# A change to a kernel

A Trainium2 kernel in raw Bass. Each change is traced through the code before it is run; then its result is given, and at the end why.

## The inputs

The reference program's inputs, by name, type and shape:

~~~text
L0_attn_a_x: float32 [8, 512, 128]
L0_attn_a_Wq: float32 [128, 128]
L0_attn_a_Wk: float32 [128, 128]
L0_attn_a_Wv: float32 [128, 128]
L0_attn_a_Wo: float32 [128, 128]
L0_attn_b_W_attn: float32 [384, 128]
L0_attn_b_W_out: float32 [128, 128]
L0_ffn_Ws: float32 [128, 8]
L0_ffn_bs: float32 [8]
L0_ffn_Wg: float32 [8, 128, 344]
L0_ffn_Wu: float32 [8, 128, 344]
L0_ffn_Wd: float32 [8, 344, 128]
L1_attn_a_Wk: float32 [128, 1024]
L1_attn_a_Wv: float32 [128, 1024]
L1_attn_a_Wq: float32 [128, 1024]
L1_attn_a_Wbeta: float32 [128, 16]
L1_attn_a_Wout: float32 [1024, 128]
L1_attn_b_Wq: float32 [128, 128]
L1_attn_b_Wk: float32 [128, 128]
L1_attn_b_Wv: float32 [128, 128]
L1_attn_b_Wp: float32 [128, 128]
L1_attn_b_bp: float32 [128]
L1_attn_b_rel_embed: float32 [256, 128]
L1_ffn_gate_w: float32 [8, 128]
L1_ffn_down_w: float32 [8, 64, 128]
L1_ffn_down_b: float32 [8, 64]
L1_ffn_up_w: float32 [8, 128, 64]
L1_ffn_up_b: float32 [8, 128]
~~~

## The kernel

This version passes the check below. Parts that the changes do not touch are left out, as marked.

~~~python
from contextlib import ExitStack
import concourse.bass as bass
from concourse import mybir
F32 = mybir.dt.float32
BF16 = mybir.dt.bfloat16
ACT = mybir.ActivationFunctionType
ALU = mybir.AluOpType
AX = mybir.AxisListType
P = 128
T = 512
NT = T // P
H = 16
HD = P // H
DM = 64
NC2 = H * DM // P
E = 8
EPS = 1e-5
MASKED = -1e30
Q_PART = [0, 1, 2, 0, 1, 0]
K_PART = [0, 0, 0, 1, 1, 2]
SLOTS = len(Q_PART)
KROWS = SLOTS * HD
G4 = 4
NG = H // G4
BLOCKS = [(0, 0), (0, 1), (0, 2), (0, 3), (1, 1), (1, 2), (1, 3), (3, 3), (2, 2), (2, 3)]
SLOT = {b: n for n, b in enumerate(BLOCKS)}
COLS = len(BLOCKS) * P
JOBS = [[0], [1, 3], [2]]
JOB_AT = [0, 512, 1024]
JOB_N = [512, 512, 256]
LAYERS = ["attn_a", "moe_1", "attn_b", "moe_2", "lin_attn", "adapter_1", "rel_attn", "adapter_2"]
def build(nc, a_x, a_wq, a_wk, a_wv, a_wo, b_wattn, b_wout, m_ws, m_bs, m_wg, m_wu, m_wd,
          l_wk, l_wv, l_wq, l_wbeta, l_wout, r_wq, r_wk, r_wv, r_wp, r_bp, r_rel,
          d_gate, d_dw, d_db, d_uw, d_ub, out):
    B = a_x.shape[0]
    F = m_wg.shape[2]
    FT = [(j * P, min(P, F - j * P)) for j in range((F + P - 1) // P)]
    NF = len(FT)
    BN = d_dw.shape[1]
    KD = E * BN // P
    assert (a_x.shape[1], a_x.shape[2]) == (T, P) and r_rel.shape[0] == 2 * P and 2 * BN == P
    with ExitStack() as ctx:
        def sb(name, shape, dt=F32):
            return ctx.enter_context(nc.sbuf_tensor(name, shape, dt))
        def sem(name):
            return ctx.enter_context(nc.semaphore(name))
        ident = sb("ident", [P, P])
        identb = sb("identb", [P, P], BF16)
        mask_qk = sb("mask_qk", [P, P], BF16)
        mask_kq = sb("mask_kq", [P, P], BF16)
        keep_ge = sb("keep_ge", [P, P])
        ones = sb("ones", [P, P])
        half = sb("half", [P, 1])
        spread_q = sb("spread_q", [P, 3, H // 2, 2, 8, HD], BF16)
        spread_k = sb("spread_k", [P, 3, H // 2, 2, 8, HD], BF16)
# ... lines 56 to 58 left out
        before = sb("before", [P, E, E])
# ... lines 60 to 69 left out
        wd = sb("wd", [P, E, NF, P])
        wk_l = sb("wk_l", [P, H * DM])
        wv_l = sb("wv_l", [P, H * DM])
        wq_l = sb("wq_l", [P, H * DM])
        wbeta = sb("wbeta", [P, H])
        wout_l = sb("wout_l", [P, NC2, P])
        gateT = sb("gateT", [P, E])
        downT = sb("downT", [P, KD, P])
# ... lines 78 to 85 left out
        xn = sb("xn", [P, NT, P])
        xnT = sb("xnT", [P, T])
        values = sb("values", [P, NT, H, HD + 1])
        neg_maxT = sb("neg_maxT", [P, 2, T], BF16)
        WORK = 29800
# ... lines 91 to 105 left out
        NSTAGE = 3 + 1 + 4 + 2 + KD + KD
# ... lines 107 to 120 left out
        IC = 16
# ... lines 122 to 140 left out
        tot, at = part(at, [NT])
        l_qT, at = part(0, [NC2, T])
        l_kT, at = part(at, [NC2, T])
        l_k, at = part(at, [NT, H * DM])
        l_v, at = part(at, [NT, H * DM])
        l_vk, at = part(at, [NT, H * DM])
        l_sq, at = part(at, [2, T])
        l_sqk, at = part(at, [2, 512])
        l_wt, at = part(at, [2, 2, NT, P])
        l_st, at = part(at, [2, NT - 1, P])
        l_tmp, at = part(at, [2, NT, P])
        l_beta, at = part(at, [NT, H])
        l_ssum, at = part(at, [2, NT, H])
        l_rec, at = part(at, [2, NT, H])
        l_inv, at = part(at, [2, NT, H])
# ... lines 156 to 170 left out
        psum = ctx.enter_context(nc.psum_tensor("banks", [P, 8, 512], F32))
        def bank(n):
            return psum[:, n, :]
# ... lines 174 to 245 left out
        l_pq = sem("lin_qk_products")
        l_pn = sem("lin_kv_products")
        l_qk = sem("lin_qk_columns")
        l_kv = sem("lin_kv_rows")
        l_sqr = sem("lin_squares")
        l_ss = sem("lin_square_sums")
        l_sqks = sem("lin_key_squares")
        l_ssk = sem("lin_key_square_sums")
        l_ssc = sem("lin_square_sums_copied")
        l_norm = sem("lin_norms")
# ... lines 256 to 285 left out
        CONSTS = 6 + 2 * SLOTS + 3 + 4
        ROW_JOBS = [(3, 2, 0), (2, 3, 0), (0, 3, 3 * P), (1, 4, 0)]
# ... lines 288 to 305 left out
        lin_loads = [
            (wk_l[:, :], l_wk), (wv_l[:, :], l_wv), (wq_l[:, :], l_wq), (wbeta[:, :], l_wbeta),
            (wout_l[:, :, :], l_wout.rearrange("(c p) d -> p c d", p=P)),
        ]
# ... lines 310 to 320 left out
            def turn(b, last):
                if not last:
                    sp.wait_ge(x_done, 2)
                    sp.dma_start(x_next[:, :, :], x_rows[b + 1]).then_inc(x_in, 16)
                sp.wait_ge(x_done, 16)
                sp.dma_start(out_rows[b], x[:, :, :]).then_inc(x_out, 16)
                sp.wait_ge(ended, 4)
                sp.sem_clear(turn_sems)
                sp.nop().then_inc(started, 1)
                sp.wait_ge(x_out, 16 * b + 16)
                if not last:
                    sp.nop().then_inc(x_free, 1)
            with sp.Fori(0, B - 1) as b:
                turn(b, False)
            turn(B - 1, True)
        def pool_norm(eng, n):
            for t in range(NT):
                eng.wait_ge(normed, 12 * n + (5, 8, 11, 12)[t])
                eng.tensor_tensor(rstd[:, t:t + 1], rstd[:, t:t + 1], half[:, 0:1],
                                  ALU.pow).then_inc(rstd_ok, 1)
        def mask_q(eng, c, n):
            src = q_parts[:, n, 0:T].rearrange("p (t i) -> p i t", t=NT)[:, IC * c:IC * c + IC, :]
            return eng.tensor_tensor(q_masked[c % 2][:, n, :, :].rearrange("p i (t h) -> p i t h", t=NT),
                                     src.unsqueeze(3).to_broadcast([P, IC, NT, H]),
                                     head_of[:, :].unsqueeze(1).unsqueeze(1).to_broadcast([P, IC, NT, H]),
                                     ALU.mult)
        def pool_rel(eng):
            def mask(c):
                if c % 2 == 0:
                    return
                if c == 1:
                    eng.wait_ge(r_shift, 1)
                    eng.wait_ge(a_lo, 6)
                else:
                    eng.wait_ge(r_rel_ok, 2 * (IC // 8) * (c - 1))
                mask_q(eng, c, 1).then_inc(r_qmp, 1)
            mask(1)
            for c in range(P // IC):
                if c + 2 < P // IC:
                    mask(c + 2)
                eng.wait_ge(r_even, IC // 8 * (c + 1))
                for b in (0, 4, 7, 8):
                    v = sc[:, :, b, IC * c:IC * c + IC]
                    eng.affine_select(out=v, in_=v, compare_op=ALU.is_gt, fill=0.0, base=IC * c,
                                      pattern=[[0, H], [1, IC]],
                                      channel_multiplier=-1).then_inc(r_diag, 1)
        def pool_lin(eng):
            eng.wait_ge(xnT_ok, 5)
            eng.memset(l_st[:, :, :, :], 0.0).then_inc(l_zero, 1)
            for i in range(NC2):
                t, c = i // 2, i % 2
                eng.wait_ge(l_kv, i + 1)
                if i >= 2:
                    eng.wait_ge(l_ssk, i - 1)
                k = l_k[:, t, 512 * c:512 * c + 512]
                eng.tensor_tensor(l_sqk[:, i % 2, :], k, k, ALU.mult).then_inc(l_sqks, 1)
            eng.wait_ge(l_bok, 1)
            for c in range(NC2 + 2):
                if c < NC2:
                    eng.wait_ge(l_vks, c + 1)
                    v = l_v[:, :, P * c:P * c + P].rearrange("p t (r d) -> p t r d", r=2)
                    eng.tensor_tensor(v, v, l_beta[:, :, 2 * c:2 * c + 2].unsqueeze(3)
                                      .to_broadcast([P, NT, 2, DM]), ALU.mult).then_inc(l_bv, 1)
                if c >= 2:
                    eng.wait_ge(l_ts, c - 1)
                    eng.wait_ge(l_bv, c - 1)
                    v = l_v[:, :, P * (c - 2):P * (c - 1)]
                    eng.tensor_tensor(v, v, l_tmp[:, c % 2, :, :], ALU.add).then_inc(l_os, 1)
        @block.gpsimd
        def _(eng):
            zeros = [ident, identb, mask_qk, mask_kq, spread_q, spread_k, pick_max, neg_maxT]
            for z in zeros:
                eng.memset(z[...], 0.0).then_inc(zeroed, 1)
            for o in (keep_ge, head_of, pair_of, before, ones):
                eng.memset(o[...], 1.0).then_inc(zeroed, 1)
            eng.memset(half[:, :], -0.5).then_inc(zeroed, 1)
            eng.memset(values[:, :, :, HD:HD + 1], 1.0).then_inc(zeroed, 1)
            eng.wait_ge(zeroed, len(zeros) + 7)
            for m in (ident, identb):
                eng.affine_select(out=m[:, :], in_=m[:, :], compare_op=ALU.not_equal, fill=1.0, base=0,
                                  pattern=[[-1, P]], channel_multiplier=1).then_inc(const, 1)
            eng.affine_select(out=mask_qk[:, :], in_=mask_qk[:, :], compare_op=ALU.is_ge, fill=MASKED, base=0,
                              pattern=[[-1, P]], channel_multiplier=1).then_inc(const, 1)
            eng.affine_select(out=mask_kq[:, :], in_=mask_kq[:, :], compare_op=ALU.is_ge, fill=MASKED, base=0,
                              pattern=[[1, P]], channel_multiplier=-1).then_inc(const, 1)
            eng.affine_select(out=keep_ge[:, :], in_=keep_ge[:, :], compare_op=ALU.is_ge, fill=0.0, base=0,
                              pattern=[[-1, P]], channel_multiplier=1).then_inc(const, 1)
            eng.affine_select(out=before[:, :, :], in_=before[:, :, :], compare_op=ALU.is_gt, fill=0.0, base=0,
                              pattern=[[1, E], [-1, E]], channel_multiplier=0).then_inc(const, 1)
            n_const = 6
            for spread, of_slot in ((spread_q, Q_PART), (spread_k, K_PART)):
                for slot, x_part in enumerate(of_slot):
                    v = spread[:, x_part, :, :, slot, :]
                    eng.affine_select(out=v, in_=v, compare_op=ALU.not_equal, fill=1.0, base=0,
                                      pattern=[[-16, H // 2], [-8, 2], [-1, HD]],
                                      channel_multiplier=1).then_inc(const, 1)
                    n_const += 1
            for p3 in range(3):
                eng.wait_ge(const, n_const)
                eng.affine_select(out=pick_max[:, :, :], in_=pick_max[:, :, :], compare_op=ALU.not_equal,
                                  fill=1.0, base=-G4 * p3, pattern=[[-1, G4], [0, P]],
                                  channel_multiplier=1).then_inc(const, 1)
                n_const += 1
            for tab, n, width in ((head_of, H, HD), (pair_of, 2, DM)):
                eng.affine_select(out=tab[:, :], in_=tab[:, :], compare_op=ALU.is_ge, fill=0.0, base=0,
                                  pattern=[[-width, n]], channel_multiplier=1).then_inc(const, 1)
# ... lines 427 to 445 left out
        def spread_job(w, at):
            return 4 * (at // 2) + 2 * w + at % 2
        def wait_stacked(eng, n, w, at):
            if w == 0:
                eng.wait_ge(a_qst, H // 2 * n + at + 1)
            elif at < 2:
                eng.wait_ge(a_kst, 2 * n + at + 1)
            else:
                eng.wait_ge(a_ksa, (H // 2 - 2) * n + at - 1)
        def spread_bank(n, i):
            return (4 if n == 2 else 3) + i % 4
        def act_norm(eng, n):
            half_T = T // 2
            for i in range(2):
                eng.wait_ge(xn_T, 2 * n + i + 1)
                cols = slice(half_T * i, half_T * i + half_T)
                m = eng.activation(xnT[:, cols], bank(6 + i)[:, cols], ACT.Copy)
            m.then_inc(xnT_ok, 1)
        def act_parts(eng, n, scale):
            eng.wait_ge(a_proj, 3 * n + 1)
            eng.activation(qk_part(0, 0), bank(0), ACT.Copy, scale=scale).then_inc(a_hi, 1)
            eng.wait_ge(a_proj, 3 * n + 2)
            eng.activation(qk_part(1, 0), bank(1), ACT.Copy).then_inc(a_hi, 1)
            for w in range(2):
                eng.wait_ge(a_res, 2 * n + w + 1)
                eng.activation(qk_part(w, 1), res[:, w, :], ACT.Copy).then_inc(a_mid, 1)
        def act_stack(eng, n, w, at):
            i = spread_job(w, at)
            eng.wait_ge(a_spread, H * n + i + 1)
            eng.activation((q_st, k_st)[w][:, at, :], bank(spread_bank(n, i)),
                           ACT.Copy).then_inc((a_qst, a_ksa)[w], 1)
        def group_columns(eng, n, G, bk):
            eng.wait_ge(a_pv, H * n + G4 * (G + 1))
            if G >= 1:
                eng.wait_ge(a_rows, NG * n + G)
            eng.activation(xnT[:, :], bank(bk), ACT.Copy).then_inc(a_cols, 1)
        def act_attn(eng, n, scale):
            act_parts(eng, n, scale)
# ... lines 484 to 489 left out
            def max_rows(G):
                eng.wait_ge(a_maxT, NG * n + G + 1)
                if G >= 2:
                    eng.wait_ge(a_s2, 3 * (H * n + G4 * (G - 1)))
                eng.activation(neg_maxT[0:3 * G4, G % 2, :], bank(6 + G % 2)[0:3 * G4, 0:T // 2].bitcast(BF16),
                               ACT.Copy).then_inc(a_mrow, 1)
# ... lines 496 to 508 left out
            eng.wait_ge(a_oT, n + 1)
            eng.activation(xnT[:, :], bank(0), ACT.Copy).then_inc(a_oTs, 1)
        def act_moe(eng, n):
            eng.wait_ge(m_lgd, n + 1)
            eng.activation(ex[:, :, :], lgd[:, :, :], ACT.Exp).then_inc(m_ex, 1)
            for i in range(E * NF):
                w = FT[i % NF][1]
                eng.wait_ge(m_g, E * NF * n + i + 1)
                if i >= 2:
                    eng.wait_ge(m_h, E * NF * n + i - 1)
                eng.activation(silu[0:w, i % 2, :], bank(i % 2)[0:w, :], ACT.Silu).then_inc(m_silu, 1)
        def act_lin(eng):
            eng.wait_ge(l_bz, 1)
            eng.activation(l_beta[:, :, :], bank(6)[:, 0:NT * H].rearrange("p (t h) -> p t h", t=NT),
                           ACT.Exp, scale=-1.0).then_inc(l_be, 1)
            for i in range(2 * NC2):
                dst = (l_qT, l_kT)[i % 2][:, i // 2, :]
                eng.wait_ge(l_pq, i + 1)
                eng.activation(dst, bank(i % 2), ACT.Copy).then_inc(l_qk, 1)
                if i % 2 == 0:
                    eng.wait_ge(l_qk, i + 1)
                    if i >= 4:
                        eng.wait_ge(l_ss, i // 2 - 1)
                    eng.activation(l_sq[:, i // 2 % 2, :], dst, ACT.Square).then_inc(l_sqr, 1)
            eng.wait_ge(l_ssc, 1)
            eng.activation(l_inv[:, :, :, :], l_ssum[:, :, :, :], ACT.Sqrt).then_inc(l_norm, 1)
            def columns(c):
                eng.wait_ge(l_oT, c + 1)
                eng.activation(l_kT[:, c, :], bank(6 + c % 2), ACT.Copy).then_inc(l_oTs, 1)
            for c in range(NC2):
                eng.wait_ge(l_stp, c + 1)
                if c >= 2:
# ... lines 541 to 543 left out
                for r in range(2):
                    own = slice(DM * r, DM * r + DM)
                    i = eng.activation(l_st[own, c % 2, :, own],
                                       bank(2 + c % 2)[own, 0:(NT - 1) * P].rearrange("p (u d) -> p u d", d=P)[:, :, own],
                                       ACT.Copy)
                i.then_inc(l_sts, 1)
                if c >= 2:
                    columns(c - 2)
            columns(NC2 - 2)
            columns(NC2 - 1)
        def act_adapter(eng, n):
            eng.wait_ge(d_lgs, n + 1)
            eng.activation(d_ex[:, :], d_lg[:, :], ACT.Exp, bias=d_negm[:, 0:1],
                           accum_out=d_z[:, 0:1]).then_inc(d_exs, 1)
            for k in range(KD):
                eng.wait_ge(d_dn, KD * n + k + 1)
                eng.activation(d_hid[:, k, :], bank(k), ACT.Gelu, bias=down_b[:, k:k + 1]).then_inc(d_hs, 1)
            eng.wait_ge(d_wTp, n + 1)
            eng.activation(d_wT[0:E, :], bank(5)[0:E, 0:P], ACT.Copy).then_inc(d_wTs, 1)
        def act_rel(eng):
# ... lines 564 to 581 left out
            def exps(h):
                at = {0: 0, 1: P, 2: 3 * P, 3: 6 * P}
                if h >= 2:
                    eng.wait_ge(r_pT, 3 * (h - 1))
                for n, (t, bk, col) in enumerate(ROW_JOBS):
                    eng.wait_ge(r_max, 4 * h + (3 if n == 1 else n + 1))
                    eng.activation(r_prob[:, h % 2, at[t]:at[t] + (t + 1) * P],
                                   bank(bk)[:, col:col + (t + 1) * P], ACT.Exp,
                                   bias=r_neg_max[:, h % 2, t:t + 1]).then_inc(r_p, 1)
            def columns(h):
                for j in range(2):
                    eng.wait_ge(r_pT, 3 * h + j + 1)
                    if h >= 2:
                        eng.wait_ge(a_pv, 2 * H + h - 1)
                    eng.activation(r_probT[:, h % 2, JOB_AT[j]:JOB_AT[j] + JOB_N[j]],
                                   bank(5 + (3 * h + j) % 2)[:, 0:JOB_N[j]], ACT.Copy).then_inc(r_pTa, 1)
# ... lines 598 to 605 left out
            eng.wait_ge(a_oT, 3)
            eng.activation(xnT[:, :], bank(0), ACT.Copy).then_inc(a_oTs, 1)
        @block.scalar
        def _(eng):
# ... lines 610 to 629 left out
        def pe_norm(eng, n):
            for t in range(NT):
                eng.wait_ge(xn_ok, 4 * n + t + 1)
                m = eng.transpose(bank(6 + t // 2)[:, P * t:P * t + P], xn[:, t, :], ident[:, :])
                if t % 2 == 1:
                    m.then_inc(xn_T, 1)
        def pe_project(eng, n, w):
            eng.wait_ge(xnT_ok, (0, 2, 6)[n] + 1)
            eng.matmul(bank(0), w[:, 0, :], xnT[:, :], start=True, stop=True).then_inc(a_proj, 1)
            eng.matmul(bank(1), w[:, 1, :], xnT[:, :], start=True, stop=True).then_inc(a_proj, 1)
            for t in range(NT):
                m = eng.matmul(bank(2)[:, P * t:P * t + P], xnT[:, P * t:P * t + P], w[:, 2, :],
                               start=True, stop=True)
            m.then_inc(a_proj, 1)
# ... lines 644 to 657 left out
        def weigh_columns(eng, bk, h, p_cols):
            row = 32 * (h % G4)
            for s in range(NT):
                at = P * SLOT[(s, s)]
                m = eng.matmul(bank(bk)[row:row + HD + 1, P * s:T], values[:, s, h, :],
                               p_cols[:, h % 2, at:at + T - P * s], start=(s == 0), stop=(s == NT - 1))
            m.then_inc(a_pv, 1)
        def group_rows(eng, n, G, bk):
            eng.wait_ge(a_cols, NG * n + G + 1)
            for t in range(NT):
                m = eng.transpose(bank(bk)[:, P * t:P * t + P], xnT[:, P * t:P * t + P], ident[:, :])
            m.then_inc(a_rows, 1)
        def pe_out(eng, n, w, bias):
            eng.wait_ge(a_o, NG * (n + 1))
            for t in range(NT):
                m = eng.transpose(bank(0)[:, P * t:P * t + P], xn[:, t, :], ident[:, :])
            m.then_inc(a_oT, 1)
            eng.wait_ge(a_oTs, n + 1)
            for t in range(NT):
                o = bank(1 + t // 2)[:, P * (t % 2):P * (t % 2) + P]
                m = eng.matmul(o, xnT[:, P * t:P * t + P], w[:, 3, :], start=True, stop=bias is None)
                if bias is not None:
                    m = eng.matmul(o, ones[0:1, 0:P], bias, start=False, stop=True)
                if t % 2 == 1:
                    m.then_inc(a_y, 1)
        def rows_of(G):
            return ([[(hh, 3, 0)] for hh in range(G4)] + [[(hh, 2, 0)] for hh in range(G4)] +
                    [[(r, t, 0), (r + 2, t, (t + 1) * P)] for t in (1, 0) for r in range(2)])
        NROW = len(rows_of(0))
        AHEAD = 7
        def stacked(st, h, cols):
            r = h % 2
            return st[64 * r:64 * r + KROWS, h // 2, cols]
        def pe_attn(eng, n, w):
# ... lines 692 to 708 left out
            def max_columns(G):
                eng.wait_ge(a_mparts, NG * n + G + 1)
                if G == 0:
                    wait_stacked(eng, n, 1, H // 2 - 1)
                if G >= 2:
                    eng.wait_ge(a_o, NG * n + G - 1)
                for t in range(NT):
                    m = eng.transpose(bank(6 + G % 2)[0:3 * G4, P // 2 * t:P // 2 * (t + 1)].bitcast(BF16),
                                      max_part[:, G % 2, t, 0:3 * G4], identb[:, :])
                m.then_inc(a_maxT, 1)
            def score_columns(h):
# ... lines 720 to 722 left out
                for j in range(3):
# ... lines 724 to 726 left out
                    for s in JOBS[j]:
                        N = T - P * s
# ... lines 729 to 736 left out
            def weigh(h):
                G, hh = h // G4, h % G4
                eng.wait_ge(a_prob, 3 * (H * n + h + 1))
                weigh_columns(eng, 6 + G % 2, h, prob)
# ... lines 741 to 747 left out
            for h in range(H):
                G = h // G4
# ... lines 750 to 758 left out
                if h >= 1:
                    weigh(h - 1)
            weigh(H - 1)
            group_rows(eng, n, NG - 1, 6 + (NG - 1) % 2)
            pe_out(eng, n, w, None)
        def pe_moe(eng, n):
            eng.wait_ge(experts_in, 16 * len(expert_loads))
            eng.wait_ge(xnT_ok, 2 * n + 2)
            for t in range(NT):
                eng.matmul(bank(6)[:, E * t:E * t + E], xnT[:, P * t:P * t + P], ws[:, :], start=True, stop=False)
                m = eng.matmul(bank(6)[:, E * t:E * t + E], ones[0:1, 0:P], bs_row[:, :], start=False, stop=True)
            m.then_inc(m_logit, 1)
            def down(e):
                eng.wait_ge(m_h, NF * (E * n + e + 1))
                if e >= 2:
                    eng.wait_ge(m_acc, E * n + e - 1)
                for t in range(NT):
                    for j, (_, w) in enumerate(FT):
                        m = eng.matmul(bank(4 + e % 2)[:, P * t:P * t + P],
                                       hidden[0:w, e % 2, j, P * t:P * t + P], wd[0:w, e, j, :],
                                       start=(j == 0), stop=(j == NF - 1))
                m.then_inc(m_y, 1)
            for e in range(E):
                for j, (f0, w) in enumerate(FT):
                    i = NF * e + j
                    if i >= 2:
                        eng.wait_ge(m_silu, E * NF * n + i - 1)
                    eng.matmul(bank(i % 2)[0:w, :], wg[:, e, f0:f0 + w], xnT[:, :],
                               start=True, stop=True).then_inc(m_g, 1)
                    if i >= 2:
                        eng.wait_ge(m_h, E * NF * n + i - 1)
                    eng.matmul(bank(2 + i % 2)[0:w, :], wu[:, e, f0:f0 + w], xnT[:, :],
                               start=True, stop=True).then_inc(m_u, 1)
                if e >= 1:
                    down(e - 1)
            down(E - 1)
        def pe_lin(eng):
            eng.wait_ge(lin_in, 16 * len(lin_loads))
            eng.wait_ge(xnT_ok, 5)
            for t in range(NT):
                m = eng.matmul(bank(6)[:, H * t:H * t + H], xnT[:, P * t:P * t + P], wbeta[:, :],
                               start=True, stop=True)
            m.then_inc(l_bz, 1)
            def sum_squares(i):
                eng.wait_ge(l_sqr, i + 1)
                for t in range(NT):
                    at = H * t + 2 * i
                    m = eng.matmul(bank(5)[:, at:at + 2], l_sq[:, i % 2, P * t:P * t + P], pair_of[:, :],
                                   start=True, stop=True)
                m.then_inc(l_ss, 1)
            for i in range(2 * NC2):
                if i >= 2:
                    eng.wait_ge(l_qk, i - 1)
                eng.matmul(bank(i % 2), (wq_l, wk_l)[i % 2][:, P * (i // 2):P * (i // 2) + P], xnT[:, :],
                           start=True, stop=True).then_inc(l_pq, 1)
                if i >= 2:
                    eng.wait_ge(l_kv, i - 1)
                t, c = (i % 8) // 2, i % 2
                eng.matmul(bank(2 + i % 2), xnT[:, P * t:P * t + P],
                           (wk_l, wv_l)[i // 8][:, 512 * c:512 * c + 512], start=True, stop=True).then_inc(l_pn, 1)
                if i % 2 == 1:
                    sum_squares(i // 2)
            def scores(c):
                for r in range(2):
                    h = 2 * c + r
                    if h >= 2:
                        eng.wait_ge(l_wts, h - 1)
                    else:
                        eng.wait_ge(l_qk, 2 * NC2)
                    for t in range(NT):
                        m = eng.matmul(bank(r)[:, P * t:P * t + P], l_kT[64 * r:64 * r + 64, c, P * t:P * t + P],
                                       l_qT[64 * r:64 * r + 64, c, P * t:P * t + P], start=True, stop=True)
                    m.then_inc(l_sc, 1)
            def states(c):
                eng.wait_ge(l_vks, c + 1)
                if c >= 2:
                    eng.wait_ge(l_sts, c - 1)
                else:
                    eng.wait_ge(l_kv, 2 * NC2)
                for u in range(NT - 1):
                    m = eng.matmul(bank(2 + c % 2)[:, P * u:P * u + P], l_k[:, u + 1, P * c:P * c + P],
                                   l_vk[:, u + 1, P * c:P * c + P], start=True, stop=True)
                m.then_inc(l_stp, 1)
            def outputs(c):
                eng.wait_ge(l_wts, 2 * c + 2)
                eng.wait_ge(l_sums, c + 1)
                if c >= 2:
                    eng.wait_ge(l_ts, c - 1)
                else:
                    eng.wait_ge(l_ssc, 1)
                for t in range(NT):
                    o = bank(4 + c % 2)[:, P * t:P * t + P]
                    for r in range(2):
                        m = eng.matmul(o[:, DM * r:DM * r + DM], l_wt[:, c % 2, r, t, :],
                                       l_vk[:, t, P * c + DM * r:P * c + DM * r + DM],
                                       start=(r == 0), stop=(t == NT - 1 and r == 1), skip_group_check=True)
                    if t < NT - 1:
                        m = eng.matmul(o, l_qT[:, c, P * t:P * t + P], l_st[:, c % 2, t, :],
                                       start=False, stop=True, skip_group_check=True)
                m.then_inc(l_o, 1)
            def transposes(c):
                eng.wait_ge(l_os, c + 1)
                if c >= 2:
                    eng.wait_ge(l_oTs, c - 1)
                for t in range(NT):
                    m = eng.transpose(bank(6 + c % 2)[:, P * t:P * t + P], l_v[:, t, P * c:P * c + P], ident[:, :])
                m.then_inc(l_oT, 1)
            for c in range(NC2 + 3):
                if c < NC2:
                    scores(c)
                    states(c)
                if 1 <= c <= NC2:
                    outputs(c - 1)
                if c >= 3:
                    transposes(c - 3)
            eng.wait_ge(l_oTs, NC2)
            for t in range(NT):
                for c in range(NC2):
                    m = eng.matmul(bank(t // 2)[:, P * (t % 2):P * (t % 2) + P], l_kT[:, c, P * t:P * t + P],
                                   wout_l[:, c, :], start=(c == 0), stop=(c == NC2 - 1))
                if t % 2 == 1:
                    m.then_inc(l_y, 1)
        def pe_adapter(eng, n):
            eng.wait_ge(xnT_ok, (6, 8)[n])
            for k in range(KD):
                eng.matmul(bank(k), downT[:, k, :], xnT[:, :], start=True, stop=True).then_inc(d_dn, 1)
                if k == 0:
                    eng.wait_ge(d_pool, n + 1)
                    eng.matmul(bank(6)[:, 0:E], pool_rep[:, :], gateT[:, :], start=True,
                               stop=True).then_inc(d_gate_ok, 1)
            eng.wait_ge(d_ws, n + 1)
            eng.transpose(bank(5)[0:E, 0:P], d_w[:, :], ident[:, :]).then_inc(d_wTp, 1)
            eng.wait_ge(d_wTs, n + 1)
            eng.wait_ge(d_hs, KD * (n + 1))
# ... lines 893 to 900 left out
        def pe_rel(eng, w):
# ... lines 902 to 926 left out
            def qk(h, j):
# ... lines 928 to 937 left out
                for s in JOBS[j]:
                    N = T - P * s
# ... lines 940 to 945 left out
            def rows(h):
                eng.wait_ge(r_sum, 3 * (h + 1))
                for i, (t, bk, col) in enumerate(ROW_JOBS):
                    if h >= 1 and i != 2:
                        eng.wait_ge(r_p, 4 * (h - 1) + (1, 3, 3, 4)[i])
                    for s in range(t + 1):
                        m = eng.transpose(bank(bk)[:, col + P * s:col + P * s + P], sc[:, h, SLOT[(s, t)], :],
                                          ident[:, :])
                    if i != 1:
                        m.then_inc(r_sT, 1)
            def columns(h, j):
# ... lines 957 to 969 left out
                for b in range(first, first + JOB_N[j] // P):
                    s, t = BLOCKS[b]
                    m = eng.transpose(bank(5 + k % 2)[:, P * (b - first):P * (b - first) + P],
                                      r_prob[:, h % 2, at[t] + P * s:at[t] + P * s + P], ident[:, :])
                m.then_inc(r_pT, 1)
            def weigh(h):
                G, hh = h // G4, h % G4
                eng.wait_ge(r_pTa, 2 * h + 2)
                eng.wait_ge(r_pTv, h + 1)
                if hh == 0 and G >= 1:
                    eng.wait_ge(a_cols, 2 * NG + G)
                weigh_columns(eng, 7, h, r_probT)
# ... lines 982 to 1002 left out
        def _(eng):
            eng.wait_ge(loaded, 16 * len(loads))
            eng.wait_ge(const, CONSTS)
            for n in range(NSTAGE):
                m = eng.transpose(bank(n // 4)[:, P * (n % 4):P * (n % 4) + P], stage[:, n, :], ident[:, :])
                if n % 4 == 3 or n == NSTAGE - 1:
                    m.then_inc(stage_T, 1)
            eng.transpose(bank(6)[:, 0:E], stage_gate[0:E, :], ident[0:E, 0:E]).then_inc(stage_T, 1)
            eng.wait_ge(weights, 6)
            with eng.Fori(0, B) as b:
# ... lines 1013 to 1031 left out
        def _(eng):
            steps = [0]
            def link(ins):
                steps[0] += 1
                ins.then_inc(step, 1)
                eng.wait_ge(step, steps[0])
            def flat(n):
                return bank(n).rearrange("p (t d) -> p t d", t=NT)
            def norm(n, rest_of_x=None):
# ... lines 1041 to 1043 left out
                for seen, what, t in ((0, "stats", 0), (0, "stats", 1), (1, "mean", 0), (0, "stats", 2),
# ... lines 1045 to 1052 left out
                    if what == "stats":
                        m = eng.bn_stats(stats[:, t, :], src[:, t, :])
                    elif what == "mean":
                        m = eng.bn_aggr(moments[:, t, :], stats[:, t, :])
                    else:
                        m = eng.tensor_scalar(rstd[:, t:t + 1], moments[:, t, 1:2], EPS, None, ALU.add)
                    m.then_inc(normed, 1)
                for t in range(NT):
# ... lines 1061 to 1063 left out
            def add_to_x(bk, done, n, src=x):
                def half(i):
                    eng.wait_ge(done, 2 * n + i + 1)
                    tiles = slice(2 * i, 2 * i + 2)
                    eng.tensor_tensor(x[:, tiles, :], src[:, tiles, :],
                                      bank(bk + i)[:, 0:2 * P].rearrange("p (t d) -> p t d", t=2),
                                      ALU.add).then_inc(x_done, 1)
                half(0)
                return lambda: half(1)
            def parts_of_qk(n, scale):
                for w in range(2):
# ... lines 1075 to 1088 left out
            def stack_k(n, at):
                i = spread_job(1, at)
                eng.wait_ge(a_spread, H * n + i + 1)
                eng.tensor_copy(k_st[:, at, :], bank(spread_bank(n, i))).then_inc(a_kst, 1)
            def heads_out(n, G, bk, inv):
                eng.wait_ge(a_rows, NG * n + G + 1)
                o = bank(bk).rearrange("p (t h d) -> p t h d", t=NT, h=G4)
                link(eng.reciprocal(inv[:, G % 2, :, :].unsqueeze(3), o[:, :, :, HD:HD + 1]))
                eng.tensor_tensor(
                    xn[:, :, HD * G4 * G:HD * G4 * (G + 1)].rearrange("p t (h d) -> p t h d", h=G4),
                    o[:, :, :, 0:HD], inv[:, G % 2, :, :].unsqueeze(3).to_broadcast([P, NT, G4, HD]),
                    ALU.mult).then_inc(a_o, 1)
            def attn(n, scale):
                parts_of_qk(n, scale)
                def row_max(G, jobs):
                    for i in jobs:
                        k = NROW * (NG * n + G) + i
                        eng.wait_ge(a_s1, k + 1)
                        job = rows_of(G)[i]
                        hh, t, _ = job[0]
                        src = bank((NROW * G + i) % 3)[:, 0:len(job) * (t + 1) * P]
                        src = src.rearrange("p (h k) -> p h k", h=len(job))
                        hs = slice(hh, hh + 2 * len(job) - 1, 2)
                        eng.tensor_reduce(neg_max[:, G % 2, t, hs], src, AX.X, ALU.max,
                                          negate=True).then_inc(a_max, 1)
                def split_max(G):
                    b = G % 2
                    eng.wait_ge(a_max, NROW * (NG * n + G + 1))
                    hi, mid, lo = (max_part[:, b, :, G4 * p:G4 * p + G4] for p in range(3))
                    link(eng.tensor_copy(hi, neg_max[:, b, :, :]))
                    link(eng.tensor_tensor(max_res[:, b, :, :], neg_max[:, b, :, :], hi, ALU.subtract))
                    link(eng.tensor_copy(mid, max_res[:, b, :, :]))
                    eng.tensor_tensor(lo, max_res[:, b, :, :], mid, ALU.subtract).then_inc(a_mparts, 1)
# ... lines 1122 to 1138 left out
            def moe(n):
                eng.wait_ge(m_logit, n + 1)
                link(eng.tensor_copy(lg[:, :, :], bank(6)[:, 0:NT * E].rearrange("p (t e) -> p t e", t=NT)))
                link(eng.tensor_reduce(top[:, :], lg[:, :, :], AX.X, ALU.max))
                eng.tensor_tensor(lgd[:, :, :], lg[:, :, :], top[:, :].unsqueeze(2).to_broadcast([P, NT, E]),
                                  ALU.subtract).then_inc(m_lgd, 1)
                mine = lg[:, :, :].unsqueeze(3).to_broadcast([P, NT, E, E])
                other = lg[:, :, :].unsqueeze(2).to_broadcast([P, NT, E, E])
                link(eng.tensor_tensor(eq[:, :, :, :], other, mine, ALU.is_equal))
                link(eng.tensor_tensor(eq[:, :, :, :], eq[:, :, :, :],
                                       before[:, :, :].unsqueeze(1).to_broadcast([P, NT, E, E]), ALU.mult))
                link(eng.tensor_tensor(gt[:, :, :, :], other, mine, ALU.is_gt))
                link(eng.tensor_tensor(gt[:, :, :, :], gt[:, :, :, :], eq[:, :, :, :], ALU.add))
                link(eng.tensor_reduce(rank[:, :, :], gt[:, :, :, :], AX.X, ALU.add))
                eng.wait_ge(m_ex, n + 1)
                link(eng.scalar_tensor_tensor(out=mix[:, :, :], in0=rank[:, :, :], scalar=2.0, in1=ex[:, :, :],
                                              op0=ALU.is_lt, op1=ALU.mult))
                link(eng.tensor_reduce(tot[:, :], mix[:, :, :], AX.X, ALU.add))
                link(eng.reciprocal(tot[:, :], tot[:, :]))
                eng.tensor_tensor(mix[:, :, :], mix[:, :, :], tot[:, :].unsqueeze(2).to_broadcast([P, NT, E]),
                                  ALU.mult).then_inc(m_mix, 1)
                def add(e):
                    eng.wait_ge(m_y, E * n + e + 1)
                    if e == 0:
                        eng.wait_ge(m_mix, n + 1)
                    else:
                        eng.wait_ge(m_acc, E * n + e)
                    for t in range(NT):
                        i = eng.scalar_tensor_tensor(out=x[:, t, :], in0=bank(4 + e % 2)[:, P * t:P * t + P],
                                                     scalar=mix[:, t, e:e + 1], in1=x[:, t, :],
                                                     op0=ALU.mult, op1=ALU.add)
                    i.then_inc(m_acc, 1)
                    if e == E - 1:
                        eng.wait_ge(m_acc, E * (n + 1))
                        eng.nop().then_inc(x_done, 2)
                for e in range(E):
                    for j, (_, w) in enumerate(FT):
                        i = NF * e + j
                        eng.wait_ge(m_u, E * NF * n + i + 1)
                        eng.wait_ge(m_silu, E * NF * n + i + 1)
                        if e >= 2:
                            eng.wait_ge(m_y, E * n + e - 1)
                        eng.tensor_tensor(hidden[0:w, e % 2, j, :], silu[0:w, i % 2, :], bank(2 + i % 2)[0:w, :],
                                          ALU.mult).then_inc(m_h, 1)
                    if e >= 1:
                        add(e - 1)
                add(E - 1)
            def lin():
                eng.wait_ge(l_be, 1)
                link(eng.tensor_scalar(l_beta[:, :, :], l_beta[:, :, :], 1.0, None, ALU.add))
                eng.reciprocal(l_beta[:, :, :], l_beta[:, :, :]).then_inc(l_bok, 1)
                for i in range(2 * NC2):
                    t, c = (i % 8) // 2, i % 2
                    eng.wait_ge(l_pn, i + 1)
                    eng.tensor_copy((l_k, l_v)[i // 8][:, t, 512 * c:512 * c + 512], bank(2 + i % 2))\
                       .then_inc(l_kv, 1)
                    if 1 <= i <= NC2:
                        j = i - 1
                        eng.wait_ge(l_sqks, j + 1)
                        eng.tensor_reduce(l_ssum[:, 1, j // 2, 8 * (j % 2):8 * (j % 2) + 8],
                                          l_sqk[:, j % 2, :].rearrange("p (h d) -> p h d", d=DM), AX.X,
                                          ALU.add).then_inc(l_ssk, 1)
                eng.wait_ge(l_ss, NC2)
                eng.tensor_copy(l_ssum[:, 0, :, :].rearrange("p t h -> p (t h)"),
                                bank(5)[:, 0:NT * H]).then_inc(l_ssc, 1)
                eng.wait_ge(l_norm, 1)
                eng.wait_ge(l_ssc, 1)
                eng.wait_ge(l_ssk, NC2)
                link(eng.tensor_scalar(l_inv[:, :, :, :], l_inv[:, :, :, :], 1e-18, None, ALU.max))
                link(eng.reciprocal(l_rec[:, :, :, :], l_inv[:, :, :, :]))
                link(eng.tensor_tensor(l_rec[:, :, :, :], l_rec[:, :, :, :], l_ssum[:, :, :, :], ALU.mult))
                link(eng.tensor_tensor(l_inv[:, :, :, :], l_inv[:, :, :, :], l_rec[:, :, :, :], ALU.add))
                link(eng.tensor_scalar(l_inv[:, :, :, :], l_inv[:, :, :, :], 0.5, None, ALU.mult))
                link(eng.tensor_scalar(l_inv[:, :, :, :], l_inv[:, :, :, :], 1e-12, None, ALU.max))
                link(eng.reciprocal(l_inv[:, :, :, :], l_inv[:, :, :, :]))
                link(eng.tensor_scalar(l_inv[:, 0, :, :], l_inv[:, 0, :, :], float(DM) ** -0.5, None, ALU.mult))
                eng.wait_ge(l_kv, 2 * NC2)
                def scale_values(c):
                    src = l_v[:, :, P * c:P * c + P].rearrange("p t (r d) -> p t r d", r=2)
                    dst = l_vk[:, :, P * c:P * c + P].rearrange("p t (r d) -> p t r d", r=2)
                    eng.tensor_tensor(dst, src,
                                      l_inv[:, 1, :, 2 * c:2 * c + 2].unsqueeze(3).to_broadcast([P, NT, 2, DM]),
                                      ALU.mult).then_inc(l_vks, 1)
                def mask_scores(c):
                    for r in range(2):
                        h = 2 * c + r
                        eng.wait_ge(l_sc, h + 1)
                        if c >= 2:
                            eng.wait_ge(l_o, c - 1)
                        eng.tensor_tensor(l_wt[:, c % 2, r, :, :], flat(r),
                                          keep_ge[:, :].unsqueeze(1).to_broadcast([P, NT, P]),
                                          ALU.mult).then_inc(l_wts, 1)
                def sum_states(c):
                    eng.wait_ge(l_sts, c + 1)
                    s = [l_st[:, c % 2, u, :] for u in range(NT - 1)]
                    link(eng.tensor_tensor(s[1], s[1], s[2], ALU.add))
                    eng.tensor_tensor(s[0], s[0], s[1], ALU.add).then_inc(l_sums, 1)
                def scale_out(c):
                    eng.wait_ge(l_o, c + 1)
                    if c >= 2:
                        eng.wait_ge(l_os, c - 1)
                    o = bank(4 + c % 2).rearrange("p (t r d) -> p t r d", t=NT, r=2)
                    dst = l_tmp[:, c % 2, :, :].rearrange("p t (r d) -> p t r d", r=2)
                    eng.tensor_tensor(dst, o,
                                      l_inv[:, 0, :, 2 * c:2 * c + 2].unsqueeze(3).to_broadcast([P, NT, 2, DM]),
                                      ALU.mult).then_inc(l_ts, 1)
                scale_values(0)
                scale_values(1)
                for c in range(NC2):
                    mask_scores(c)
                    if c + 2 < NC2:
                        scale_values(c + 2)
                    sum_states(c)
                    if c >= 1:
                        scale_out(c - 1)
                scale_out(NC2 - 1)
                return add_to_x(0, l_y, 0)
            def adapter(n):
                eng.wait_ge(xnT_ok, (6, 8)[n])
                link(eng.tensor_reduce(pooled[:, 0:1], xnT[:, :], AX.X, ALU.add))
                eng.tensor_scalar(pool_rep[:, :], ones[:, :], pooled[:, 0:1], 1.0 / T, ALU.mult,
                                  ALU.mult).then_inc(d_pool, 1)
                eng.wait_ge(d_gate_ok, n + 1)
                link(eng.tensor_copy(d_lg[:, :], bank(6)[:, 0:E]))
                eng.tensor_reduce(d_negm[:, 0:1], d_lg[:, :], AX.X, ALU.max, negate=True).then_inc(d_lgs, 1)
                mine = d_lg[:, :].unsqueeze(2).to_broadcast([P, E, E])
                other = d_lg[:, :].unsqueeze(1).to_broadcast([P, E, E])
                link(eng.tensor_tensor(d_eq[:, :, :], other, mine, ALU.is_equal))
                link(eng.tensor_tensor(d_eq[:, :, :], d_eq[:, :, :], before[:, :, :], ALU.mult))
                link(eng.tensor_tensor(d_gt[:, :, :], other, mine, ALU.is_gt))
                link(eng.tensor_tensor(d_gt[:, :, :], d_gt[:, :, :], d_eq[:, :, :], ALU.add))
                link(eng.tensor_reduce(d_rank[:, :], d_gt[:, :, :], AX.X, ALU.add))
                eng.wait_ge(d_exs, n + 1)
                link(eng.scalar_tensor_tensor(out=d_w[:, :], in0=d_rank[:, :], scalar=2.0, in1=d_ex[:, :],
                                              op0=ALU.is_lt, op1=ALU.mult))
                link(eng.tensor_reduce(d_s[:, 0:1], d_w[:, :], AX.X, ALU.add))
                link(eng.scalar_tensor_tensor(out=d_s[:, 0:1], in0=d_z[:, 0:1], scalar=1e-8, in1=d_s[:, 0:1],
                                              op0=ALU.mult, op1=ALU.add))
                link(eng.reciprocal(d_s[:, 0:1], d_s[:, 0:1]))
                eng.tensor_scalar(d_w[:, :], d_w[:, :], d_s[:, 0:1], None, ALU.mult).then_inc(d_ws, 1)
                eng.wait_ge(d_ws, n + 1)
                link(eng.tensor_scalar(d_w4[:, :], d_w[:, 0:E:2], pair_of[:, 0:1], None, ALU.mult))
                link(eng.scalar_tensor_tensor(out=d_w4[:, :], in0=d_w[:, 1:E:2], scalar=pair_of[:, 1:2],
                                              in1=d_w4[:, :], op0=ALU.mult, op1=ALU.add))
                for k in range(KD):
                    i = eng.tensor_scalar(d_up[:, k, :], upT[:, k, :], d_w4[:, k:k + 1], None, ALU.mult)
                i.then_inc(d_ups, 1)
                return add_to_x(4, d_y, n)
            def rel():
                parts_of_qk(2, float(HD) ** -0.5)
                def mask(c):
                    if c == 0:
                        eng.wait_ge(r_shift, 1)
                        eng.wait_ge(a_lo, 6)
                    if c >= 2:
                        eng.wait_ge(r_rel_ok, 2 * (IC // 8) * (c - 1))
                    mask_q(eng, c, 0).then_inc(r_qm, 1)
                    if c % 2 == 0:
                        mask_q(eng, c, 1).then_inc(r_qm, 1)
# ... lines 1298 to 1313 left out
                eng.wait_ge(r_diag, 4 * (P // IC))
                def add(h, j):
                    k = 3 * h + j
                    eng.wait_ge(r_main, k + 1)
                    b = JOB_AT[j] // P
                    v = sc[:, h, b:b + JOB_N[j] // P, :].rearrange("p b i -> p (b i)")
                    eng.tensor_tensor(v, v, bank(k % 2)[:, 0:JOB_N[j]], ALU.add).then_inc(r_sum, 1)
                def row_max(h):
                    for i, (t, bk, col) in enumerate(ROW_JOBS):
                        eng.wait_ge(r_sT, 3 * h + (1, 2, 2, 3)[i])
                        eng.tensor_reduce(r_neg_max[:, h % 2, t:t + 1], bank(bk)[:, col:col + (t + 1) * P], AX.X,
                                          ALU.max, negate=True).then_inc(r_max, 1)
                def column(h):
                    eng.wait_ge(r_pT, 3 * h + 3)
                    if h >= 2:
                        eng.wait_ge(a_pv, 2 * H + h - 1)
                    eng.tensor_copy(r_probT[:, h % 2, JOB_AT[2]:JOB_AT[2] + JOB_N[2]],
                                    bank(5 + (3 * h + 2) % 2)[:, 0:JOB_N[2]]).then_inc(r_pTv, 1)
                for i in range(H + 2):
                    if i < H:
                        add(i, 0)
                        add(i, 1)
                    if 1 <= i <= H:
                        row_max(i - 1)
                    if i < H:
                        add(i, 2)
                    if i >= 2:
                        column(i - 2)
# ... lines 1342 to 1390 left out
_INS = ['L0_attn_a_x', 'L0_attn_a_Wq', 'L0_attn_a_Wk', 'L0_attn_a_Wv', 'L0_attn_a_Wo', 'L0_attn_b_W_attn',
# ... lines 1392 to 1395 left out
def kernel(**inputs):
# ... lines 1397 to 1402 left out
    for name in _INS:
        a = _np.ascontiguousarray(inputs[name])
        arrays[f"in_{name}_dram"] = a
        args.append(nc.dram_tensor(f"in_{name}_dram", a.shape, _mybir.dt.from_np(a.dtype), kind="ExternalInput").ap())
    shape = arrays["in_L0_attn_a_x_dram"].shape
    args.append(nc.dram_tensor("out_0_dram", shape, _mybir.dt.float32, kind="ExternalOutput").ap())
# ... lines 1409 to 1412 left out
~~~

## The check

Each version is built for the chip and then run in the instruction-level simulator with its race detector on. The run must end, and the outputs must be finite and agree with the reference within bounds. A version can fail by a data race, a semaphore race, a deadlock, NaN or inf, wrong values, a read of memory that it has not written, or a refusal by the build. The simulator fills memory that was never written with NaN and refuses most reads of bytes that still belong to an earlier tile.

## Change 1, to the kernel above

~~~diff
--- before.py
+++ after.py
@@ -368,11 +368,11 @@
             eng.wait_ge(xnT_ok, 5)
             eng.memset(l_st[:, :, :, :], 0.0).then_inc(l_zero, 1)
             for i in range(NC2):
-                t, c = i // 2, i % 2
-                eng.wait_ge(l_kv, i + 1)
+                half, t = i // NT, i % NT
+                eng.wait_ge(l_kv, NC2 + i + 1)
                 if i >= 2:
                     eng.wait_ge(l_ssk, i - 1)
-                k = l_k[:, t, 512 * c:512 * c + 512]
+                k = l_k[:, t, 512 * half:512 * half + 512]
                 eng.tensor_tensor(l_sqk[:, i % 2, :], k, k, ALU.mult).then_inc(l_sqks, 1)
             eng.wait_ge(l_bok, 1)
             for c in range(NC2 + 2):
@@ -806,18 +806,32 @@
                     m = eng.matmul(bank(5)[:, at:at + 2], l_sq[:, i % 2, P * t:P * t + P], pair_of[:, :],
                                    start=True, stop=True)
                 m.then_inc(l_ss, 1)
+            def key_rows(i):
+                if i >= 2:
+                    eng.wait_ge(l_kv, NC2 + i - 1)
+                half, t = i // NT, i % NT
+                eng.wait_ge(l_qk, 2 * NT * (half + 1))
+                for u in range(NT):
+                    m = eng.transpose(bank(2 + i % 2)[:, P * u:P * u + P],
+                                      l_kT[:, NT * half + u, P * t:P * t + P], ident[:, :])
+                m.then_inc(l_pn, 1)
             for i in range(2 * NC2):
                 if i >= 2:
                     eng.wait_ge(l_qk, i - 1)
                 eng.matmul(bank(i % 2), (wq_l, wk_l)[i % 2][:, P * (i // 2):P * (i // 2) + P], xnT[:, :],
                            start=True, stop=True).then_inc(l_pq, 1)
-                if i >= 2:
-                    eng.wait_ge(l_kv, i - 1)
-                t, c = (i % 8) // 2, i % 2
-                eng.matmul(bank(2 + i % 2), xnT[:, P * t:P * t + P],
-                           (wk_l, wv_l)[i // 8][:, 512 * c:512 * c + 512], start=True, stop=True).then_inc(l_pn, 1)
+                if i < NC2:
+                    if i >= 2:
+                        eng.wait_ge(l_kv, i - 1)
+                    t, c = i // 2, i % 2
+                    eng.matmul(bank(2 + i % 2), xnT[:, P * t:P * t + P], wv_l[:, 512 * c:512 * c + 512],
+                               start=True, stop=True).then_inc(l_pn, 1)
+                elif i % 2 == 1:
+                    key_rows((i - NC2) // 2)
                 if i % 2 == 1:
                     sum_squares(i // 2)
+            for i in range(NT, 2 * NT):
+                key_rows(i)
             def scores(c):
                 for r in range(2):
                     h = 2 * c + r
@@ -1187,17 +1201,23 @@
                 eng.wait_ge(l_be, 1)
                 link(eng.tensor_scalar(l_beta[:, :, :], l_beta[:, :, :], 1.0, None, ALU.add))
                 eng.reciprocal(l_beta[:, :, :], l_beta[:, :, :]).then_inc(l_bok, 1)
-                for i in range(2 * NC2):
-                    t, c = (i % 8) // 2, i % 2
+                def reduce_keys(j):
+                    half, t = j // NT, j % NT
+                    eng.wait_ge(l_sqks, j + 1)
+                    eng.tensor_reduce(l_ssum[:, 1, t, 8 * half:8 * half + 8],
+                                      l_sqk[:, j % 2, :].rearrange("p (h d) -> p h d", d=DM), AX.X,
+                                      ALU.add).then_inc(l_ssk, 1)
+                for i in range(NC2):
                     eng.wait_ge(l_pn, i + 1)
-                    eng.tensor_copy((l_k, l_v)[i // 8][:, t, 512 * c:512 * c + 512], bank(2 + i % 2))\
+                    eng.tensor_copy(l_v[:, i // 2, 512 * (i % 2):512 * (i % 2) + 512], bank(2 + i % 2))\
                        .then_inc(l_kv, 1)
-                    if 1 <= i <= NC2:
-                        j = i - 1
-                        eng.wait_ge(l_sqks, j + 1)
-                        eng.tensor_reduce(l_ssum[:, 1, j // 2, 8 * (j % 2):8 * (j % 2) + 8],
-                                          l_sqk[:, j % 2, :].rearrange("p (h d) -> p h d", d=DM), AX.X,
-                                          ALU.add).then_inc(l_ssk, 1)
+                for i in range(NC2):
+                    half, t = i // NT, i % NT
+                    eng.wait_ge(l_pn, NC2 + i + 1)
+                    eng.tensor_copy(l_k[:, t, 512 * half:512 * half + 512], bank(2 + i % 2)).then_inc(l_kv, 1)
+                    if i >= 1:
+                        reduce_keys(i - 1)
+                reduce_keys(NC2 - 1)
                 eng.wait_ge(l_ss, NC2)
                 eng.tensor_copy(l_ssum[:, 0, :, :].rearrange("p t h -> p (t h)"),
                                 bank(5)[:, 0:NT * H]).then_inc(l_ssc, 1)
~~~

### Trace

1. The hunks, in order.
 - `pool_lin`: the index split becomes `half, t = i // NT, i % NT`. The wait on `l_kv` moves up by NC2. Reads of `l_k`, writes of `l_sqk`, increments of `l_sqks`.
 - `pe_lin`: new `key_rows(i)`, which transposes `l_kT` into bank 2 or 3 and increments `l_pn`. The main loop now projects only the values (`wv_l`) for i < NC2, and calls `key_rows` at odd i from 9. Four more `key_rows` calls follow the loop.
 - `lin`: value copies come first (`l_v`), then key copies (`l_k`), both counted by `l_kv`. `reduce_keys` writes `l_ssum[:, 1, ...]` and increments `l_ssk`.

2. Constants: H = 16, DM = 64, P = 128, so NC2 = 8; T = 512 gives NT = 4. `l_pn` and `l_kv` therefore still total 16 each: 8 value steps and 8 key steps.

3. Are the contents of `l_k` right? `key_rows(i)` reads `l_kT[:, NT * half + u, P * t:P * t + P]` and puts it at columns P*u. Vector copies the bank to `l_k[:, t, 512 * half:512 * half + 512]`. For i = 5, half = 1 and t = 1: chunks 4 to 7 land in columns 512 to 1023 of token tile 1. Chunk c belongs at column 128*c, so the layout agrees. The square sums go to `8 * half:8 * half + 8`, which are the eight heads of 64 columns in that half. Values agree.

4. Is `l_kT` written before the transposes? ScalarE writes chunk j of `l_kT` at its trip 2j + 1, making `l_qk` 2j + 2. Half 0 needs chunk 3, hence 8, and the wait is `2 * NT * (half + 1)` = 8. Half 1 needs chunk 7, hence 16, and the wait gives 16. Closed by `eng.wait_ge(l_qk, 2 * NT * (half + 1))`. The operands are fp32 in SBUF with the fp32 `ident`, and each output is 128 fp32 columns of a PSUM bank; four of them fill exactly 2 KiB.

5. Can the new order deadlock? At PE trips 9, 11, 13, 15, `key_rows(0)` to `key_rows(3)` run. `key_rows(2)` waits for `l_kv` 9, which Vector reaches after `l_pn` 9, from `key_rows(0)`. Vector's key trip 1 copies to `l_kv` 10, then `reduce_keys(0)` waits for `l_sqks` 1, for which Pool needs `l_kv` 9. `key_rows(3)` needs `l_kv` 10, already given before that reduce. The last, `key_rows(7)`, needs `l_kv` 14: key copy 5, which needs `l_pn` 14 from `key_rows(5)`. Pool trip 2 waits for `l_ssk` 1, from `reduce_keys(0)`, before key copy 2. Pool trip 7 waits for `l_ssk` 6, which `reduce_keys(5)` gives after key copy 6. `l_qk` 16 depends on ScalarE alone with `l_pq` and `l_ss`, and PE has passed the loop by then. No cycle.

6. Is `l_sqk` reused safely? Pool trip i writes slot i % 2 after `l_ssk` i - 1, which is the reduce of trip i - 2. Vector reads trip j after `l_sqks` j + 1. Pool reads `l_k` step i after `l_kv` 8 + i + 1, which is that key copy. Closed.

7. Are banks 2 and 3 free when `key_rows` begins? Value trips 0 to 7 on PE alternate bank 2 (even) and bank 3 (odd). Trip 6 writes bank 2 after `l_kv` 5; trip 7 writes bank 3 after `l_kv` 6. Vector reads trip 6's result in bank 2 and then makes `l_kv` 7; it reads trip 7's in bank 3 and makes `l_kv` 8.
 The next writer of bank 2 is `key_rows(0)` at PE trip 9. Its guard is `if i >= 2: eng.wait_ge(l_kv, NC2 + i - 1)`, so with i = 0 the wait is skipped. The value it would have taken is 8 + 0 - 1 = 7, precisely the release of bank 2. For `key_rows(1)` at trip 11 the skipped value is 8, the release of bank 3.

8. Does another wait order these? The removed lines did: in the old loop, trips 8 and 9 ran `eng.wait_ge(l_kv, i - 1)` with 7 and 8. In the new loop, PE trips 8 and 9 wait for `l_qk` 7 and 8; `key_rows(0)` waits for `l_qk` 8; `sum_squares(3)` at trip 7 and `sum_squares(4)`, after `key_rows(0)`, wait for `l_sqr`. `l_qk` and `l_sqr` are raised by ScalarE in `act_lin`. Its loop waits only on `l_pq`, `l_qk` and `l_ss`, all from PE or ScalarE. The printed part of `act_lin` up to the norms has no wait on Vector work of this loop. So PE's latest knowledge of Vector at `key_rows(0)` is `l_kv` 6, from trip 7.

9. Could `key_rows(1)` be covered later? Between trips 9 and 11, PE waits only on `l_qk` 9 and 10 and `l_sqr` 5. None carries `l_kv` 8. The first PE wait on `l_kv` after trip 7 is in `key_rows(2)`, for 9. Two unordered pairs exist: Vector's `tensor_copy` of bank 2 (value 6) against the transposes of `key_rows(0)`, and of bank 3 (value 7) against `key_rows(1)`.

10. Does the usual timing excuse it? PE runs about two ScalarE copies and two matmuls past trip 7, so Vector has often finished, but no wait of PE says so. The Trainium skill's PSUM page states that hardware does not arbitrate a TensorE write and a VectorE read on one bank and quadrant, and asks for a semaphore guard by bank. A late Vector copy would take transposed keys as values.

11. The remaining places. `states(0)` and `states(1)` wait for `l_kv` 16, which covers all key copies out of banks 2 and 3. `scale_values` follows `eng.wait_ge(l_kv, 2 * NC2)`. `scores` writes banks 0 and 1 after `l_qk` 16. ScalarE's `columns(c)` overwrites `l_kT` only after `l_oT`, raised by PE well after every transpose of `key_rows`; the l_oT chain passes through `l_os` and `l_wts`, after PE's own scores. In `pool_lin` and `key_rows` the name `half` is local, so the constant `half` used in `pool_norm` is untouched.

12. Weighing: layout, counts and progress close. The missing wait for `l_kv` 7 and 8 before the first two `key_rows` leaves a read and a write of one PSUM bank unordered on every schedule. The forecast is a data race reported on bank 2, between the value copy of trip 6 and the transposes of `key_rows(0)`, with bank 3 following.

Verdict before the run: it fails with a data race (chance of passing: 4 in 100).

### Result

The version failed with a data race.

~~~text
PsumBankConflict: PSUM bank conflict (core 0): PE WRITE(banks) and the earlier DVE READ(banks) both use PSUM bank 2, partitions 0-31, and nothing orders them: the earlier instruction is DVE instruction #401 and engine PE is only synchronized with DVE instructions through #400.
Prior Instruction I-6498 : DVE TensorCopy wait:S[lin_kv_products]>=7 out=[dt.float32@work_set+15360:[[29800, 128], [1, 512]]] in=[dt.float32@banks_set+1024:[[4096, 128], [1, 512]]]  update:S[lin_kv_rows]++1
Current Instruction I-3453 :  PE Matmult wait:S[lin_qk_columns]>=8 out=[dt.float32@banks_set+1024:[[4096, 128], [1, 128]]] in=[dt.float32@ident_set:[[128, 128], [1, 128]], dt.float32@work_set+4096:[[29800, 128], [1, 128]]] start_tensor_calc=True stop_tensor_calc=True is_transpose=True tile_size=(128, 128) tile_position=(0, 0) 
~~~

## Trying a fix

Step 7 of the trace found this fault: with `i = 0` the guard in `key_rows` skips `l_kv` 7, so the transposes meet DVE instruction #401, trip 6's copy out of bank 2; PE knows DVE only through #400, `l_kv` 6. Bank 3 lacks 8. The repair must supply both waits.

~~~diff
--- before.py
+++ after.py
@@ -808,6 +808,5 @@
                 m.then_inc(l_ss, 1)
             def key_rows(i):
-                if i >= 2:
-                    eng.wait_ge(l_kv, NC2 + i - 1)
+                eng.wait_ge(l_kv, NC2 + i - 1)
                 half, t = i // NT, i % NT
                 eng.wait_ge(l_qk, 2 * NT * (half + 1))
~~~

The unconditional wait takes 7 for bank 2 and 8 for bank 3, so each first transpose follows the value copy that empties its bank; later calls keep their waits. Values 7 and 8 need only value copies, fed by `l_pn` 7 and 8, which PE gives by trip 7, so no cycle arises. Counts and space do not change. What remains is a second fault hidden by the first, for instance in left-out overlays of the work area, which seems unlikely. Chance of passing: 93 in 100.

The patched version passed the check.

The pass confirms that the wait in `key_rows`, now unconditional, closes the reported bank 2 pair and lets the run end; the patched version was not run on a chip. Bank 3 is closed by the same line, though no run tested it alone. The patch cures the fault with exactly the two missing waits and keeps the whole change. The forecast's risk of a hidden fault in left-out overlays of the work area was a guess, and none showed.

## Why change 1 failed

The rule is that where another engine was the last to read a PSUM bank, TensorE may write the same quadrants of it again only when some wait, on that engine or through a chain of other engines, orders the write after the read. In the kernel before the change, trips 8 and 9 of the one PE loop ran `eng.wait_ge(l_kv, i - 1)`, with 7 and 8. The new loop counts its trips from 0, so `if i >= 2` treats banks 2 and 3 as free while the value products may still be in them.

A chip is exposed too: the Trainium skill's PSUM page says that the hardware does not arbitrate a TensorE write and a VectorE read on one bank and quadrant, and that a collision gives an error and mostly wrong reads. How often the timing meets was not run.

The trace in hindsight. The verdict was right. Steps 7 to 9 decided it, and they hold: the skipped waits are the ones that matter, and no ScalarE count stands in for them. Step 10's "Vector has often finished" is a guess at timing on which the verdict does not rest. The bank 3 pair of step 9 was not reported by itself: the message names bank 2 alone. Its pass also bears out steps 3 to 6 under the check: layout, progress and slot reuse held.

To carry over. When a loop of PSUM writes is split and a new loop reuses the banks of an earlier one, check that the new loop's first writes are still ordered after the last reads of the old one; an `if i >= 2` guard is right only if the banks start free or an earlier wait already gives that order.
